# Software-pipelined second normalisation of the dense pass across edge chunks, and a bfloat16 three-part bias matmul

A Trainium2 kernel in raw Bass, reviewed for correctness before it was run.

## The reference

~~~python
import numpy as np
import jax
import jax.numpy as jnp
def _softmax(x, axis=-1):
    return jax.nn.softmax(x, axis=axis)
def _gelu(x):
    return jax.nn.gelu(x, approximate=True)
def _silu(x):
    return jax.nn.silu(x)
def _sigmoid(x):
    return jax.nn.sigmoid(x)
def _layernorm(x, axis=-1, eps=1e-05):
    m = jnp.mean(x, axis=axis, keepdims=True)
    v = jnp.var(x, axis=axis, keepdims=True)
    return (x - m) / jnp.sqrt(v + eps)
def _scatter_add(tgt, idx, src, axis=0):
    return tgt.at[idx].add(src)
def _segment_sum(src, seg, n):
    return jax.ops.segment_sum(src, seg, n)
kernel_name = 'mk_gnn_resnorm_d2_gnn_r64_8f3bf7'
def setup_inputs(seed: int=0):
    np.random.seed(seed)
    _w = jnp.asarray
    def _rec_inputs():
        import jax
        import jax.numpy as jnp
        _gk = jax.random.key(seed)
        x = -0.0005121 + 1.001 * jax.random.normal(jax.random.fold_in(_gk, 1), (100000, 32), jnp.float32)
        src = jax.random.randint(jax.random.fold_in(_gk, 2), (25000,), 0, 100000, jnp.int32)
        dst = jax.random.randint(jax.random.fold_in(_gk, 3), (25000,), 0, 100000, jnp.int32)
        _o = jnp.argsort(dst, stable=True)
        src = src[_o]
        dst = dst[_o]
        edge_attr_4 = 0.000398945 + 1.00003 * jax.random.normal(jax.random.fold_in(_gk, 11), (25000, 4), jnp.float32)
        edge_weight = jax.random.uniform(jax.random.fold_in(_gk, 13), (25000,), jnp.float32, 0.0, 1)
        return (x, src, dst, edge_attr_4, edge_weight)
    x, src, dst, edge_attr_4, edge_weight = _rec_inputs()
    def _L0_gnn_setup():
        import jax, jax.numpy as jnp
        import numpy as np
        N_NODES = 100000
        N_EDGES = 25000
        IN_DIM = 32
        HID = 64
        OUT_DIM = 32
        EDGE_DIM = 4
        key = jax.random.key(seed)
        ks = jax.random.split(key, 12)
        x = jax.random.normal(ks[0], (N_NODES, IN_DIM), dtype=jnp.float32)
        edge_index = jax.random.randint(ks[1], (2, N_EDGES), 0, N_NODES, dtype=jnp.int32)
        edge_attr = jax.random.normal(ks[2], (N_EDGES, EDGE_DIM), dtype=jnp.float32)
        def lin(k, fan_in, fan_out):
            kw, kb = jax.random.split(k)
            bound = 1.0 / np.sqrt(fan_in)
            W = jax.random.uniform(kw, (fan_in, fan_out), minval=-bound, maxval=bound, dtype=jnp.float32)
            b = jax.random.uniform(kb, (fan_out,), minval=-bound, maxval=bound, dtype=jnp.float32)
            return (W, b)
        W1, b1 = lin(ks[3], 2 * IN_DIM, HID)
        W2, b2 = lin(ks[4], HID, 2 * HID)
        W3, b3 = lin(ks[5], 2 * HID, HID)
        W4, b4 = lin(ks[6], HID, OUT_DIM)
        return {'x': x, 'edge_index': edge_index, 'edge_attr': edge_attr, 'W1': W1, 'b1': b1, 'W2': W2, 'b2': b2, 'W3': W3, 'b3': b3, 'W4': W4, 'b4': b4}
    _L0_gnn_all = _L0_gnn_setup()
    _L0_gnn_in = {k: v for k, v in _L0_gnn_all.items() if k in ('W1', 'b1', 'W2', 'b2', 'W3', 'b3', 'W4', 'b4')}
    del _L0_gnn_all
    def _L1_gnn_setup():
        import jax, jax.numpy as jnp
        import numpy as np
        N_NODES = 100000
        N_EDGES = 50000
        D_IN = 32
        D_OUT = 32
        K = 3
        key = jax.random.key(seed)
        k1, k2, k3, k4 = jax.random.split(key, 4)
        x = jax.random.normal(k1, (N_NODES, D_IN), dtype=jnp.float32)
        edge_index = jax.random.randint(k2, (2, N_EDGES), 0, N_NODES, dtype=jnp.int32)
        edge_weight = jax.random.uniform(k3, (N_EDGES,), dtype=jnp.float32)
        W = jax.random.normal(k4, (K, D_IN, D_OUT), dtype=jnp.float32) * 0.1
        b = jnp.zeros((D_OUT,), dtype=jnp.float32)
        return {'x': x, 'edge_index': edge_index, 'edge_weight': edge_weight, 'W': W, 'b': b}
    _L1_gnn_all = _L1_gnn_setup()
    _L1_gnn_in = {k: v for k, v in _L1_gnn_all.items() if k in ('W', 'b')}
    del _L1_gnn_all
    return {'x': x, 'src': src, 'dst': dst, 'edge_attr_4': edge_attr_4, 'edge_weight': edge_weight, 'L0_gnn_W1': _L0_gnn_in['W1'], 'L0_gnn_b1': _L0_gnn_in['b1'], 'L0_gnn_W2': _L0_gnn_in['W2'], 'L0_gnn_b2': _L0_gnn_in['b2'], 'L0_gnn_W3': _L0_gnn_in['W3'], 'L0_gnn_b3': _L0_gnn_in['b3'], 'L0_gnn_W4': _L0_gnn_in['W4'], 'L0_gnn_b4': _L0_gnn_in['b4'], 'L1_gnn_W': _L1_gnn_in['W'], 'L1_gnn_b': _L1_gnn_in['b']}
def reference(x, src, dst, edge_attr_4, edge_weight, L0_gnn_W1, L0_gnn_b1, L0_gnn_W2, L0_gnn_b2, L0_gnn_W3, L0_gnn_b3, L0_gnn_W4, L0_gnn_b4, L1_gnn_W, L1_gnn_b):
    import jax
    import jax.numpy as jnp
    def _L0_gnn_ref(x, edge_index, edge_attr, W1, b1, W2, b2, W3, b3, W4, b4):
        import jax, jax.numpy as jnp
        import numpy as np
        N_NODES = 100000
        N_EDGES = 25000
        IN_DIM = 32
        HID = 64
        OUT_DIM = 32
        EDGE_DIM = 4
        j_idx = edge_index[0]
        i_idx = edge_index[1]
        x_j = x[j_idx]
        x_i = x[i_idx]
        msg = jnp.concatenate([x_i, x_j - x_i], axis=-1)
        h = jax.nn.relu(msg @ W1 + b1)
        h = jax.nn.relu(h @ W2 + b2)
        h = jax.nn.relu(h @ W3 + b3)
        m = h @ W4 + b4
        s = jax.ops.segment_sum(m, i_idx, num_segments=N_NODES)
        cnt = jax.ops.segment_sum(jnp.ones((m.shape[0],), m.dtype), i_idx, num_segments=N_NODES)
        return s / jnp.maximum(cnt, 1.0)[:, None]
    def _L1_gnn_ref(x, edge_index, edge_weight, W, b):
        import jax, jax.numpy as jnp
        import numpy as np
        N_NODES = 100000
        N_EDGES = 50000
        D_IN = 32
        D_OUT = 32
        K = 3
        src, dst = (edge_index[0], edge_index[1])
        n = x.shape[0]
        deg = jax.ops.segment_sum(edge_weight, dst, num_segments=n)
        dinv = jnp.where(deg > 0, jax.lax.rsqrt(jnp.maximum(deg, 1e-12)), 0.0)
        w_hat = -dinv[dst] * edge_weight * dinv[src]
        def prop(v):
            return jax.ops.segment_sum(w_hat[:, None] * v[src], dst, num_segments=n)
        Tx0 = x
        Tx1 = prop(Tx0)
        out = Tx0 @ W[0] + Tx1 @ W[1]
        Tx2 = 2.0 * prop(Tx1) - Tx0
        out = out + Tx2 @ W[2]
        out = out + b
        return jax.nn.relu(out)
    edge_index = jnp.stack([src, dst])
    x = _layernorm(x + _L0_gnn_ref(x, edge_index, edge_attr_4, L0_gnn_W1, L0_gnn_b1, L0_gnn_W2, L0_gnn_b2, L0_gnn_W3, L0_gnn_b3, L0_gnn_W4, L0_gnn_b4), axis=-1)
    x = _layernorm(x + _L1_gnn_ref(x, edge_index, edge_weight, L1_gnn_W, L1_gnn_b), axis=-1)
    return x
_drawn_inputs = setup_inputs
def setup_inputs(seed=0):
    import zlib
    import numpy as np
    out = dict(_drawn_inputs(seed))
    spreads = {'L1_gnn_b': (0.0, 0.1)}
    factors = {'L0_gnn_W1': 4.203,
     'L0_gnn_b1': 8.0,
     'L0_gnn_W2': 3.705,
     'L0_gnn_b2': 8.0,
     'L0_gnn_W3': 3.205,
     'L0_gnn_b3': 5.2,
     'L0_gnn_b4': 4.045}
    for name, (base, spread) in spreads.items():
        noise = np.random.default_rng([zlib.crc32(name.encode()), seed]).standard_normal(out[name].shape)
        drawn = base * np.exp(spread * noise) if base else spread * noise
        out[name] = jnp.asarray(drawn.astype(out[name].dtype))
    for name, factor in factors.items():
        out[name] = (out[name] * factor).astype(out[name].dtype)
    return out
~~~

## The kernel before

This version passed the check below.

Parts that the change does not touch are left out, as marked.

~~~python
from contextlib import ExitStack
import concourse.bass as bass
from concourse import mybir
ALU = mybir.AluOpType
ACT = mybir.ActivationFunctionType
AX = mybir.AxisListType.X
F32 = mybir.dt.float32
I32 = mybir.dt.int32
F16 = mybir.dt.float16
P = 128
BIG = 1 << 20
PAD = (1 << 17) - 4
EPS = 1e-5
OFF = 2
def build(nc, x, src, dst, edge_weight, W1, b1, W2, b2, W3, b3, W4, b4, Wc, bc, out):
    N, D = x.shape
    E = src.shape[0]
    H1, H2, H3 = W1.shape[1], W2.shape[1], W3.shape[1]
    C = 14
    T = -(-E // (P * 2 * C)) * 2 * C
    LOOPS = T // (2 * C)
    FULL, REM = E // T, E % T
    PAIRS = [4, 3]
    UNITS = C // 2
    C2 = 2 * C
    R = 60
    NK = 13
    TAILP, TAILR = 40, 4
    assert P * R * NK + TAILP * TAILR == N and 2 * D == H1 and sum(PAIRS) == UNITS
    BANKS = [4, 4, 4, 3]
    FBANKS = [4, 4, 4, 2]
    RT32 = float(D) ** 0.5
    B_BOTH = LOOPS - 1
    C_BOTH = NK - B_BOTH - 2
    ctx = ExitStack()
    with ctx:
        def sb(name, shape, dt=F32):
            return ctx.enter_context(nc.sbuf_tensor(name, shape, dt))
        def sem(name):
            return ctx.enter_context(nc.semaphore(name))
        dst_x = sb("dst_x", [P, T + 2], I32)
        dst_up = sb("dst_up", [P, T], I32)
        src_i = sb("src_i", [P, T], I32)
# ... lines 44 to 72 left out
        S = sb("S", [P, T, D])
# ... lines 74 to 97 left out
        b2c = sb("b2c", [P, 1])
        b3c = sb("b3c", [P, 1])
        b4r = sb("b4r", [P, D])
        ident = sb("ident", [P, P])
        ident16 = sb("ident16", [P, P], F16)
        wd = sb("wd", [P, P])
        wd2 = sb("wd2", [P, P])
        wf = sb("wf", [P, D])
        wf2 = sb("wf2", [D, D])
        brow = sb("brow", [1, 512])
        onerow = sb("onerow", [1, P])
        tails = sb("tails", [P, D])
        spans = sb("spans", [P, D])
        rstd = sb("rstd", [P, T])
        tailT = sb("tailT", [D, P])
        spanT = sb("spanT", [D, P])
        carT = sb("carT", [D, P])
        car = sb("car", [P, 4, D])
        carc = sb("carc", [P, D])
        xin = sb("xin", [P, R, D])
        x1d = sb("x1d", [P, R, D])
        sqd = sb("sqd", [P, R, D])
        rd = sb("rd", [P, R, D])
        od = sb("od", [P, R, D])
        x1T = sb("x1T", [P, 2, 512])
        st = sb("st", [P, 8, R])
        Z = [a[:, :, :].rearrange("p r f -> p (r f)")[:, 0:C * 4 * D].rearrange("p (t f) -> p t f", f=4 * D)
             for a in (xin, x1d)]
        ZT = sb("ZT", [P, 2, 512])
        sqf = sb("sqf", [P, C2, D])
        bank = [ctx.enter_context(nc.psum_tensor(f"bank{i}", [P, 512], F32)) for i in range(8)]
# ... lines 129 to 132 left out
        x1T_ps = [bank[0], bank[1]]
        hd_ps = [bank[2], bank[3]]
        ZT_ps = [bank[4], bank[5]]
        hf_ps = bank[7]
        y1_dram = nc.dram_tensor("y1_by_slot", [P * T, D], F32, kind="Internal").ap()
        y2_dram = nc.dram_tensor("y2_by_slot", [P * T, D], F32, kind="Internal").ap()
# ... lines 139 to 235 left out
        NODE_DMAS, EDGE_DMAS = 4, 5
        WT_DMAS = 32
        block = ctx.enter_context(nc.Block())
        @block.sync
        def _(sp):
# ... lines 241 to 252 left out
            sp.dma_start(dst_up[1:P, :], edge_rows(dst, 0, 0, FULL, T)).then_inc(s_edges, 16)
            with nc.allow_non_contiguous_dma(reason="one neighbour for each partition"):
                sp.dma_start(dst_x[1:P, 0:1], edge_rows(dst, 0, 0, FULL, T)[:, T - 1:T]).then_inc(s_edges, 16)
                sp.dma_start(dst_x[0:FULL - 1, T + 1:T + 2],
# ... lines 257 to 270 left out
            wt(b2c[:, :], b2.rearrange("(p o) -> p o", o=1))
            wt(b4r[:, :], b4.rearrange("(o f) -> o f", o=1).broadcast_to([P, D]))
            for g in range(4):
                h = g * D
                wt(wd[h:h + D, h:h + D], Wc[0])
                wt(wd2[h:h + D, h:h + D], Wc[2])
            wt(wf[0:D, :], Wc[0])
            wt(wf2[:, :], Wc[2])
            wt(wf[D:2 * D, :], Wc[1])
            wt(wf[2 * D:3 * D, :], Wc[2])
            wt(wf[3 * D:3 * D + 1, :], bc.rearrange("(o f) -> o f", o=1))
            wt(brow.rearrange("o (r f) -> o r f", f=D),
               bc.rearrange("(o r f) -> o r f", o=1, r=1).broadcast_to([1, 512 // D, D]))
            sp.dma_start(xin[:, :, :], x_d[:, 0:R, :]).then_inc(s_xin, 16)
            with sp.Fori(0, LOOPS) as i:
                need(sp, v_y1, i + 1)
                sp.dma_start(y1_st[:, bass.ds(i * C2, C2), :], T1[:, bass.ds(i * C2, C2), :]).then_inc(s_y1, 16)
            def dense_io(k):
                need(sp, v_dxc, k + 1)
                sp.dma_start(xin[:, :, :], x_d[:, bass.ds(k * R + R, R), :]).then_inc(s_xin, 16)
                need(sp, v_od, k + 1)
                sp.dma_start(out_d[:, bass.ds(k * R, R), :], od[:, :, :]).then_inc(s_od, 16)
                sp.wait_ge(s_od, (k + 1) * 16)
                sp.sem_inc(o_od)
            with sp.Fori(0, LOOPS) as k:
                dense_io(k)
            with sp.Fori(0, LOOPS) as i:
                need(sp, v_y2, i + 1)
                sp.dma_start(y2_st[:, bass.ds(i * C2, C2), :], T1[:, bass.ds(i * C2, C2), :]).then_inc(s_y2, 16)
            with sp.Fori(LOOPS, NK - 1) as k:
                dense_io(k)
            need(sp, v_dxc, NK)
            sp.dma_start(xin[0:TAILP, 0:TAILR, :], x_tail).then_inc(s_xin, 16)
            need(sp, v_od, NK)
            sp.dma_start(out_d[:, (NK - 1) * R:NK * R, :], od[:, :, :]).then_inc(s_od, 16)
            sp.wait_ge(s_od, 16 * NK)
            sp.sem_inc(o_od)
            need(sp, v_od, NK + 1)
            sp.dma_start(out_tail, od[0:TAILP, 0:TAILR, :]).then_inc(s_od, 16)
            sp.wait_ge(s_od, 16 * (NK + 1))
            with sp.Fori(0, LOOPS) as i:
                for s in range(2):
                    sp.wait_ge(s_sc[s], (i + 1) * (16 * C))
                    sp.sem_inc(o_sc)
        @block.gpsimd
        def _(pool):
            pool.sem_inc(p_idx, OFF)
            pool.sem_inc(p_corr, OFF)
            top_node = pool.to_reg(N - 1)
            top_slot = pool.to_reg(P * T - 1)
            nc.gpsimd.memset(ident[:, :], 0.0).then_inc(p_id, 1)
            pool.wait_ge(p_id, 1)
            nc.gpsimd.affine_select(out=ident[:, :], in_=ident[:, :], compare_op=ALU.not_equal, fill=1.0,
                                    base=0, pattern=[[-1, P]], channel_multiplier=1).then_inc(p_id, 1)
            def rows(s, ring, table, idx, k, top, done):
                nc.gpsimd.indirect_dma_start(
                    out=ring, out_offset=None, in_=table,
                    in_offset=bass.IndirectOffsetOnAxis(ap=idx[:, s, k:k + 1], axis=0),
                    bounds_check=top, oob_is_err=False).then_inc(done, 16)
            pool.wait_ge(s_nodes, 16 * NODE_DMAS)
            pool.wait_ge(v_rings, 2)
            with pool.Fori(0, LOOPS) as i:
                for s in range(2):
                    c = i * 2 + s
                    need(pool, a_xd, c - 1)
                    nc.gpsimd.tensor_copy(di_ring[:, s, :], dst_x[:, bass.ds(c * C + 1, C)]).then_inc(p_idx, 1)
                    nc.gpsimd.tensor_copy(si_ring[:, s, :], src_i[:, bass.ds(c * C, C)]).then_inc(p_idx, 1)
                    need(pool, p_idx, c * 2 + 2)
                    pool.sem_inc(p_begun)
                    for k in range(C):
                        rows(s, x_ring[:, s, k, 0:D], x[:, :], di_ring, k, top_node, s_gx[s])
# ... lines 342 to 348 left out
            for stage, (stored, table) in enumerate(((s_y1, y1_dram), (s_y2, y2_dram))):
                pool.wait_ge(stored, 16 * LOOPS)
                with pool.Fori(0, LOOPS) as i:
                    for s in range(2):
                        c = i * 2 + s + stage * 2 * LOOPS
                        need(pool, v_y, c - 1)
                        nc.gpsimd.tensor_copy(si_ring[:, s, :], slot_i[:, bass.ds((i * 2 + s) * C, C)]).then_inc(p_idx, 1)
                        need(pool, p_idx, c + 4 * LOOPS + 1)
                        pool.sem_inc(p_begun)
                        for k in range(C):
                            rows(s, y_ring[:, s, k, :], table[:, :], si_ring, k, top_slot, s_gy[s])
            pool.wait_ge(s_od, 16 * (NK + 1))
            with pool.Fori(0, LOOPS) as i:
                for s in range(2):
                    c = i * 2 + s
                    need(pool, o_sc, c - 1)
                    nc.gpsimd.tensor_copy(di_ring[:, s, :], scat_i[:, bass.ds(c * C, C)]).then_inc(p_idx, 1)
                    need(pool, p_idx, c + 8 * LOOPS + 1)
                    need(pool, v_o, c + 1)
                    pool.sem_inc(p_begun)
                    for k in range(C):
                        nc.gpsimd.indirect_dma_start(
                            out=out[:, :], out_offset=bass.IndirectOffsetOnAxis(ap=di_ring[:, s, k:k + 1], axis=0),
                            in_=o_ring[:, s, k, :], in_offset=None,
                            bounds_check=top_node, oob_is_err=False).then_inc(s_sc[s], 16)
            for s in range(2):
                pool.wait_ge(s_sc[s], 16 * C * LOOPS)
        @block.tensor
        def _(pe):
# ... lines 378 to 388 left out
            pe.wait_ge(v_diag, 1)
            pe.matmul(dq_ps[:, 0:P], ones[:, 0:P], diag[:, :], start=True, stop=True).then_inc(t_d0, 1)
            carry(0)
            pe.wait_ge(v_wts, 1)
# ... lines 393 to 417 left out
            def mlp_1(c, v):
                n = PAIRS[v] * P
                need(pe, a_xT, c * 2 + v + 1)
                need(pe, a_h1, c * 2 + v)
                pe.matmul(h1_ps[:, 0:n], w1s[:, :], xT[:, 0:n], start=True, stop=True).then_inc(t_h1, 1)
            def mlp_2(c, v):
                n = PAIRS[v] * P
                need(pe, a_h1, c * 2 + v + 1)
                for g in range(2):
                    need(pe, a_h2, c * 4 + 2 * v + g - 1)
                    pe.matmul(h2_ps[g][:, 0:n], w2s[:, g, :], h1[:, 0:n], start=True, stop=True).then_inc(t_h2, 1)
            def mlp_3(c, v):
                n = PAIRS[v] * P
# ... lines 431 to 471 left out
            def dense(k, banks, pn, w0):
                def turn(b):
                    need(pe, a_dT, w0 + b - 1)
                    for g in range(banks[b]):
                        r = 4 * (g + sum(banks[0:b]))
                        ins = pe.transpose(x1T_ps[b % 2][:, g * P:g * P + pn],
                                           x1d[0:pn, r:r + 4, :].rearrange("p a b -> p (a b)"),
                                           ident[0:pn, 0:pn])
                    ins.then_inc(t_dT, 1)
                need(pe, v_dx1, k + 1)
                turn(0)
                for b in range(len(banks)):
                    if b + 1 < len(banks):
                        turn(b + 1)
                    n = banks[b]
                    need(pe, a_dT, w0 + b + 1)
                    need(pe, v_dh, w0 + b - 1)
                    pe.matmul(hd_ps[b % 2][0:pn, 0:n * P], onerow[:, 0:pn], brow[:, 0:n * P], start=True, stop=False,
                              skip_group_check=True)
                    for g in range(n):
                        ins = pe.matmul(hd_ps[b % 2][0:pn, g * P:(g + 1) * P], x1T[:, b % 2, g * P:g * P + pn],
                                        wd[:, :], start=False, stop=(g == n - 1), skip_group_check=True)
                    ins.then_inc(t_dh, 1)
            with pe.Fori(0, B_BOTH + 1) as k:
                dense(k, BANKS, P, k * 4)
            carry(2)
            with pe.Fori(B_BOTH + 1, NK) as k:
                dense(k, BANKS, P, k * 4)
            dense(NK, [1], TAILP, NK * 4)
            carry(3)
            with pe.Fori(0, LOOPS) as i:
                for s in range(2):
                    c = i * 2 + s
                    need(pe, v_z, c + 1)
                    need(pe, a_z, c + 1)
                    need(pe, v_fh, c)
# ... lines 508 to 513 left out
                    for b in range(4):
# ... lines 515 to 517 left out
                        for g in range(FBANKS[b]):
                            t = g + 4 * b
                            ins = pe.matmul(hf_ps[:, t * D:(t + 1) * D], ZT[:, b % 2, g * P:(g + 1) * P], wf[:, :],
                                            start=True, stop=True)
                        ins.then_inc(t_hf, 1)
        @block.scalar
        def _(act):
            for q in (a_leT, a_xT, a_h1, a_h2, a_h3, a_xd, a_sq, a_dsq, a_dT, a_dsq2, a_z, a_ZT, a_fsq,
                      a_sd, a_dsd, a_dsd2, a_fsd, a_mk, a_S):
                act.sem_inc(q, OFF)
            act.wait_ge(v_deg, 1)
            nc.scalar.activation(dinv[:, :], dinv[:, :], ACT.Sqrt).then_inc(a_deg, 1)
            act.wait_ge(s_wts, 16 * WT_DMAS)
            act.wait_ge(v_fill, 9)
            def deviation(ss, n, pn=P):
                return nc.scalar.activation(st[0:pn, ss, 0:n], st[0:pn, ss, 0:n], ACT.Sqrt, bias=epsc[0:pn, 0:1])
            def look(c, u, s):
# ... lines 535 to 554 left out
            def relu_3(c, v):
# ... lines 556 to 558 left out
                nc.scalar.activation(h3[:, 0:n], h3_ps[:, 0:n], ACT.Relu, bias=b3c[:, 0:1]).then_inc(a_h3, 1)
            def spread_mask(c, stage):
                need(act, v_scan, c + stage * 2 * LOOPS)
                nc.scalar.copy(mk[:, :, 1:C + 1],
                               cont[:, bass.ds(c * C, C)].rearrange("p (o t) -> p o t", o=1)
                               .broadcast_to([P, D, C])).then_inc(a_mk, 1)
            def keep_sums(c, stage):
                need(act, v_scan, c + stage * 2 * LOOPS + 1)
                o = (S, T1)[stage - 1]
                nc.scalar.copy(o[:, bass.ds(c * C, C), :],
                               sc_out[:, :, 1:C + 1].rearrange("p f t -> p t f")).then_inc(a_S, 1)
            act.wait_ge(v_const, 1)
            with act.Fori(0, LOOPS) as i:
                for s in range(2):
                    c = i * 2 + s
# ... lines 574 to 579 left out
                    x_T(c, 1)
                    nc.scalar.copy(X1[:, bass.ds(c * C, C), :], x_ring[:, s, :, 0:D]).then_inc(a_xd, 1)
                    look(c, 3, s)
                    relu_3(c, 0)
                    relu_1(c, 1)
                    look(c, 4, s)
                    spread_mask(c, 0)
                    relu_2(c, 1)
                    look(c, 5, s)
                    relu_3(c, 1)
                    look(c, 6, s)
            def square(i):
                need(act, v_xc, i + 1)
                need(act, v_ss, i)
                nc.scalar.activation(sqf[:, :, :], X1[:, bass.ds(i * C2, C2), :], ACT.Square).then_inc(a_sq, 1)
            def deviate(i):
                need(act, v_ss, i + 1)
                deviation(1, C2).then_inc(a_sd, 1)
            with act.Fori(0, LOOPS) as i:
                square(i)
                deviate(i)
            def dense_1(k, pn=P, rn=R):
                need(act, v_dxc, k + 1)
                nc.scalar.activation(sqd[0:pn, 0:rn, :], x1d[0:pn, 0:rn, :], ACT.Square).then_inc(a_dsq, 1)
            def dense_2(k, w0, pn=P, rn=R, banks=BANKS):
                need(act, v_dss, k + 1)
                deviation(4, rn, pn).then_inc(a_dsd, 1)
                for b, n in enumerate(banks):
                    need(act, t_dT, w0 + b + 1)
                    need(act, t_dh, w0 + b - 1)
                    m = n * P if pn == P else pn
                    nc.scalar.copy(x1T[:, b % 2, 0:m], x1T_ps[b % 2][:, 0:m]).then_inc(a_dT, 1)
            def dense_3(k, pn=P, rn=R):
                need(act, v_dxc2, k + 1)
                nc.scalar.activation(sqd[0:pn, 0:rn, :], rd[0:pn, 0:rn, :], ACT.Square).then_inc(a_dsq2, 1)
                need(act, v_dss2, k + 1)
                deviation(4, rn, pn).then_inc(a_dsd2, 1)
            def both(i, k, stage):
                spread_mask(i * 2, stage)
                dense_1(k)
                keep_sums(i * 2, stage)
                spread_mask(i * 2 + 1, stage)
                dense_2(k, k * 4)
                keep_sums(i * 2 + 1, stage)
                dense_3(k)
            def alone(c, stage):
                spread_mask(c, stage)
                keep_sums(c, stage)
            dense_1(0)
            dense_2(0, 0)
            dense_3(0)
            with act.Fori(0, B_BOTH) as i:
                both(i, i + 1, 1)
            for c in range(2 * B_BOTH, 2 * LOOPS):
                alone(c, 1)
            dense_1(B_BOTH + 1)
            dense_2(B_BOTH + 1, 4 * (B_BOTH + 1))
            dense_3(B_BOTH + 1)
            act.wait_ge(s_y2, 16 * LOOPS)
            with act.Fori(0, C_BOTH) as i:
                both(i, i + (B_BOTH + 2), 2)
            dense_1(NK, TAILP, TAILR)
            dense_2(NK, NK * 4, TAILP, TAILR, [1])
            dense_3(NK, TAILP, TAILR)
            for c in range(2 * C_BOTH, 2 * LOOPS):
                alone(c, 2)
            def z_part(c, s):
                nc.scalar.copy(Z[s][:, :, 0:D], X1[:, bass.ds(c * C, C), :]).then_inc(a_z, 1)
            act.wait_ge(v_const, 3)
            z_part(0, 0)
            def finish(c, s, more=True):
                for b, n in enumerate(FBANKS):
                    need(act, t_ZT, c * 4 + b + 1)
                    need(act, t_hf, c * 4 + b - 1)
                    nc.scalar.copy(ZT[:, b % 2, 0:n * P], ZT_ps[b % 2][:, 0:n * P]).then_inc(a_ZT, 1)
                if more:
                    z_part(c + 1, 1 - s)
                need(act, v_fxc, c + 1)
                nc.scalar.activation(sqf[:, 0:C, :], corr[:, 0:C, :], ACT.Square).then_inc(a_fsq, 1)
                need(act, v_fss, c + 1)
                deviation(7, C).then_inc(a_fsd, 1)
            with act.Fori(0, LOOPS - 1) as i:
                finish(i * 2, 0)
                finish(i * 2 + 1, 1)
            finish(2 * LOOPS - 2, 0)
            finish(2 * LOOPS - 1, 1, more=False)
        @block.vector
        def _(dve):
            for q in (v_le, v_cnt, v_m, v_y, v_xc, v_y1, v_y2, v_dxc, v_dx1, v_dh, v_dxc2, v_od, v_z,
                      v_fh, v_fxc, v_o, v_step, v_ss, v_dss, v_dss2, v_fss,
                      v_scan, v_x1):
                dve.sem_inc(q, OFF)
            class Steps:
                def __init__(self, base):
                    self.base, self.n = base, 0
                def done(self, ins):
                    self.n += 1
                    ins.then_inc(v_step, 1)
                def seen(self):
                    need(dve, v_step, self.base + self.n)
                def link(self, ins):
                    self.done(ins)
                    self.seen()
            at = Steps(0)
            link = at.link
            dve.memset(dst_x[:, :], PAD).then_inc(v_pad, 1)
# ... lines 686 to 697 left out
            dve.memset(wf[:, :], 0.0).then_inc(v_fill, 1)
            dve.memset(epsc[:, :], D * EPS).then_inc(v_fill, 1)
            dve.memset(ones[:, :], 1.0)
            dve.memset(zeros[:, :], 0.0)
            dve.memset(onerow[:, :], 1.0)
            dve.memset(src4[:, :], 0.0)
            dve.memset(sc_out[:, :, :], 0.0)
            dve.memset(mk[:, :, :], 0.0).then_inc(v_const, 1)
            dve.memset(carT[:, :], 0.0)
            link(dve.memset(tails[:, :], 0.0))
            dve.wait_ge(s_nodes, 16 * NODE_DMAS)
            dve.wait_ge(s_edges, 16 * EDGE_DMAS)
            dve.tensor_scalar(dst1[:, :], dst_x[:, :], 1.0, None, ALU.add)
            dve.tensor_scalar(src4[:, 0:T], src_i[:, :], 1.0, 0.25, ALU.add, ALU.mult)
            link(dve.tensor_scalar(tmp[:, :], dst_up[:, :], 1.0, None, ALU.add))
            dve.wait_ge(p_id, 2)
            dve.tensor_copy(ident16[:, :], ident[:, :])
            dve.tensor_scalar(diag[:, :], ident[:, :], dst1[:, 1:2], 0.25, ALU.mult, ALU.mult).then_inc(v_diag, 1)
            link(dve.tensor_tensor(d_diff[:, :], dst1[:, 1:T + 1], tmp[:, :], ALU.subtract))
            link(dve.tensor_scalar(d_delta[:, 0, :], d_diff[:, :], 0.25, None, ALU.mult))
            dve.scalar_tensor_tensor(out=d_delta[:, 1, :], in0=d_diff[:, :], scalar=0.25, in1=d_delta[:, 0, :],
                                     op0=ALU.mult, op1=ALU.subtract)
            dve.tensor_tensor(cont[:, :], dst1[:, 0:T], dst1[:, 1:T + 1], ALU.is_equal)
            link(dve.tensor_tensor(last[:, :], dst1[:, 1:T + 1], dst1[:, 2:T + 2], ALU.not_equal))
# ... lines 722 to 727 left out
            def carry(k, at):
                if k == 0:
                    dve.tensor_copy(tails[:, 0:1], cnt[:, T - 1:T])
                    dve.tensor_copy(tails[:, 1:2], deg[:, T - 1:T])
                    dve.tensor_copy(spans[:, :], pre[:, T - 1:T].broadcast_to([P, D])).then_inc(v_tail, 1)
                else:
                    dve.tensor_copy(tails[:, :], sc_out[:, :, C]).then_inc(v_tail, 1)
                dve.wait_ge(t_tail, k + 1)
# ... lines 736 to 754 left out
            dve.tensor_tensor(prer[:, :], pre[:, :], rcnt[:, :], ALU.mult)
            link(dve.tensor_tensor(dinv[:, :], dinv[:, :], tmp[:, :], ALU.mult))
            dve.tensor_scalar(ndinv[:, :], dinv[:, :], -1.0, None, ALU.mult)
            dve.tensor_scalar(n2dinv[:, :], dinv[:, :], -2.0, None, ALU.mult)
            link(dve.scalar_tensor_tensor(out=ndinv2[:, :], in0=dinv[:, :], scalar=-1.0, in1=dinv[:, :],
                                          op0=ALU.mult, op1=ALU.mult))
            dve.wait_ge(s_wts, 16 * WT_DMAS)
            dve.tensor_tensor(w1s[:, :], w1s[:, :], w1b[:, :], ALU.subtract)
            dve.tensor_tensor(wd[:, :], wd[:, :], wd2[:, :], ALU.subtract)
            dve.tensor_tensor(wf[0:D, :], wf[0:D, :], wf2[:, :], ALU.subtract).then_inc(v_wts, 1)
            def compare(c, u, s):
                U, b = c * UNITS + u, (s + u) % 2
                need(dve, t_leT, U - 1)
                for j in range(2):
                    t = c * C + (2 * u + j)
                    ins = dve.tensor_scalar(le[:, b, j, :], d_first[:, :], src4[:, bass.ds(t, 1)], 0.0,
                                            ALU.is_le, ALU.add, accum_out=above[:, bass.ds(t, 1)])
                ins.then_inc(v_le, 1)
            def count(c, u):
                U = c * UNITS + u
                need(dve, t_dq, U + 1)
                need(dve, v_cnt, U)
                for j in range(2):
                    t = c * C + (2 * u + j)
                    dve.tensor_scalar(hits[:, 2 * j, :], dq_ps[:, j * T:(j + 1) * T], src4[:, bass.ds(t, 1)], 0.0,
                                      ALU.is_le, ALU.add, accum_out=below[:, bass.ds(t, 1)])
                    ins = dve.tensor_scalar(hits[:, 2 * j + 1, :], dq_ps[:, j * T:(j + 1) * T], src4[:, bass.ds(t, 1)], 0.0,
                                            ALU.is_equal, ALU.add, accum_out=same[:, bass.ds(t, 1)])
                ins.then_inc(v_cnt, 1)
            def scan(at, c, stage):
                g = c + stage * 2 * LOOPS
                at.link(dve.tensor_copy(sc_in[:, :, 0], sc_out[:, :, C]))
                need(dve, a_mk, g + 1)
                if stage:
                    need(dve, a_S, g - 2 * LOOPS)
                dve.tensor_tensor_scan(sc_out[:, :, :].rearrange("p f t -> p (f t)"),
# ... lines 791 to 835 left out
            at.link(dve.memset(sc_out[:, :, C], 0.0))
            def norm_sum(at, rows, k, n, pn=P):
                at.link(dve.tensor_reduce(st[0:pn, k, 0:n], rows, AX, ALU.add))
            def centre(o, rows, k, n, pn=P):
                return dve.scalar_tensor_tensor(out=o, in0=over_f(st[0:pn, k, 0:n], n), scalar=-1.0 / D, in1=rows,
                                                op0=ALU.mult, op1=ALU.add)
            def norm_squares(sq, k, n, pn=P):
                return dve.tensor_reduce(st[0:pn, k, 0:n], sq, AX, ALU.add)
            def scaled(o, rows, k, n, pn=P):
                return dve.scalar_tensor_tensor(out=o, in0=rows, scalar=RT32, in1=over_f(st[0:pn, k, 0:n], n),
                                                op0=ALU.mult, op1=ALU.mult)
            def invert(at, k, n, pn=P):
                at.link(dve.reciprocal(st[0:pn, k, 0:n], st[0:pn, k, 0:n]))
            base = end_A + at.n
            def add_carry(i):
                Xc = X1[:, bass.ds(i * C2, C2), :]
                need(dve, p_corr, i + 1)
                dve.tensor_tensor(Xc, Xc, T1[:, bass.ds(i * C2, C2), :], ALU.add).then_inc(v_xc, 1)
            def make_y1(i, at):
                cols = bass.ds(i * C2, C2)
# ... lines 856 to 865 left out
            add_carry(0)
            with dve.Fori(0, LOOPS - 1) as i:
                add_carry(i + 1)
                at = Steps(i * 2 + base)
                make_y1(i, at)
            base += 2 * (LOOPS - 1)
            at = Steps(base)
            make_y1(LOOPS - 1, at)
            need(dve, v_y1, LOOPS)
            with dve.Fori(0, LOOPS) as i:
                cols = bass.ds(i * C2, C2)
                dve.scalar_tensor_tensor(out=X1[:, cols, :], in0=X1[:, cols, :], scalar=RT32,
                                         in1=over_f(rstd[:, cols], C2), op0=ALU.mult, op1=ALU.mult).then_inc(v_x1, 1)
            base += at.n
            def weigh(at, c, s, i, stage):
                dve.wait_ge(s_gy[s], (i + (1 + (stage - 1) * LOOPS)) * (16 * C))
                need(dve, v_scan, c + stage * 2 * LOOPS)
                dve.tensor_tensor(sc_in[:, :, 1:C + 1], y_ring[:, s, :, :].rearrange("p t f -> p f t"),
                                  w_eff[:, bass.ds(c * C, C)].rearrange("p (o t) -> p o t", o=1)
                                  .broadcast_to([P, D, C]), ALU.mult).then_inc(v_y, 1)
                scan(at, c, stage)
                if stage == 1:
                    cols = bass.ds(c * C, C)
                    at.done(dve.tensor_tensor(T1[:, cols, :], sums, over_f(ndinv2[:, cols], C), ALU.mult))
            def dense_a(at, k, pn=P, rn=R):
                dve.wait_ge(s_xin, (k + 1) * 16)
                norm_sum(at, xin[0:pn, 0:rn, :], 3, rn, pn)
                centre(x1d[0:pn, 0:rn, :], xin[0:pn, 0:rn, :], 3, rn, pn).then_inc(v_dxc, 1)
            def dense_b(at, k, pn=P, rn=R):
                need(dve, a_dsq, k + 1)
                norm_squares(sqd[0:pn, 0:rn, :], 4, rn, pn).then_inc(v_dss, 1)
                need(dve, a_dsd, k + 1)
                invert(at, 4, rn, pn)
                scaled(x1d[0:pn, 0:rn, :], x1d[0:pn, 0:rn, :], 4, rn, pn).then_inc(v_dx1, 1)
            def dense_c(at, k, w0, pn=P, rn=R, banks=BANKS):
                need(dve, v_dx1, k + 1)
                for b, n in enumerate(banks):
                    need(dve, t_dh, w0 + b + 1)
                    r = 4 * sum(banks[0:b])
                    rows = x1d[0:pn, r:r + 4 * n, :]
                    dve.scalar_tensor_tensor(
                        out=rd[0:pn, r:r + 4 * n, :].rearrange("p a b -> p (a b)"),
                        in0=hd_ps[b % 2][0:pn, 0:n * P], scalar=0.0,
                        in1=rows.rearrange("p a b -> p (a b)"), op0=ALU.max, op1=ALU.add).then_inc(v_dh, 1)
                need(dve, v_dh, w0 + len(banks))
                norm_sum(at, rd[0:pn, 0:rn, :], 3, rn, pn)
                centre(rd[0:pn, 0:rn, :], rd[0:pn, 0:rn, :], 3, rn, pn).then_inc(v_dxc2, 1)
                need(dve, a_dsq2, k + 1)
                norm_squares(sqd[0:pn, 0:rn, :], 4, rn, pn).then_inc(v_dss2, 1)
                need(dve, a_dsd2, k + 1)
                invert(at, 4, rn, pn)
                need(dve, o_od, k)
                scaled(od[0:pn, 0:rn, :], rd[0:pn, 0:rn, :], 4, rn, pn).then_inc(v_od, 1)
            def both(at, i, k, stage):
                dense_a(at, k)
                weigh(at, i * 2, 0, i, stage)
                dense_b(at, k)
                weigh(at, i * 2 + 1, 1, i, stage)
                dense_c(at, k, k * 4)
            at = Steps(base)
            dense_a(at, 0)
            dense_b(at, 0)
            dense_c(at, 0, 0)
            base += at.n
            K_B = 8
            with dve.Fori(0, B_BOTH) as i:
                at = Steps(i * K_B + base)
                both(at, i, i + 1, 1)
                assert at.n == K_B, at.n
            base += K_B * B_BOTH
            at = Steps(base)
            for c in range(2 * B_BOTH, 2 * LOOPS):
                weigh(at, c, c % 2, c // 2, 1)
            carry(2, at)
            at.link(dve.tensor_tensor(prer[:, :], pre[:, :], ndinv2[:, :], ALU.mult))
            base += at.n
            with dve.Fori(0, LOOPS) as i:
                at = Steps(i + base)
                cols = bass.ds(i * C2, C2)
                need(dve, v_y2, i)
                at.link(dve.tensor_tensor(corr[:, :, :], over_f(prer[:, cols], C2), over_t(car[:, 2, :], C2), ALU.mult))
                dve.tensor_tensor(T1[:, cols, :], T1[:, cols, :], corr[:, :, :], ALU.add).then_inc(v_y2, 1)
            base += LOOPS
            at = Steps(base)
            need(dve, a_S, 2 * LOOPS)
            at.link(dve.memset(sc_out[:, :, C], 0.0))
            dense_a(at, B_BOTH + 1)
            dense_b(at, B_BOTH + 1)
            dense_c(at, B_BOTH + 1, 4 * (B_BOTH + 1))
            base += at.n
            K_C = 6
            with dve.Fori(0, C_BOTH) as i:
                at = Steps(i * K_C + base)
                both(at, i, i + (B_BOTH + 2), 2)
                assert at.n == K_C, at.n
            base += K_C * C_BOTH
            at = Steps(base)
            dense_a(at, NK, TAILP, TAILR)
            dense_b(at, NK, TAILP, TAILR)
            dense_c(at, NK, NK * 4, TAILP, TAILR, [1])
            need(dve, v_od, NK + 1)
            for z in Z:
                at.link(dve.memset(z[:, :, 3 * D:4 * D], 0.0))
                dve.memset(z[:, :, 3 * D:3 * D + 1], 1.0).then_inc(v_const, 1)
            for c in range(2 * C_BOTH, 2 * LOOPS):
                weigh(at, c, c % 2, c // 2, 2)
            carry(3, at)
            base += at.n
            def z_rows(at, c, s):
                cols = bass.ds(c * C, C)
                zr = cz[:, 0:C, :]
                need(dve, v_z, c)
                at.link(dve.tensor_tensor(zr, over_f(pre[:, cols], C), over_t(car[:, 2, :], C), ALU.mult))
                at.link(dve.tensor_tensor(zr, S[:, cols, :], zr, ALU.add))
                at.link(dve.tensor_tensor(Z[s][:, :, D:2 * D], zr, over_f(ndinv[:, cols], C), ALU.mult))
                at.link(dve.tensor_tensor(zr, over_f(pre[:, cols], C), over_t(car[:, 3, :], C), ALU.mult))
                at.link(dve.tensor_tensor(zr, T1[:, cols, :], zr, ALU.add))
                dve.tensor_tensor(Z[s][:, :, 2 * D:3 * D], zr, over_f(n2dinv[:, cols], C), ALU.mult).then_inc(v_z, 1)
            def finish(at, c, s, more=True):
                if more:
                    z_rows(at, c + 1, 1 - s)
                cols = bass.ds(c * C, C)
                cr = corr[:, 0:C, :]
                need(dve, v_o, c)
# ... lines 990 to 993 left out
                need(dve, v_fh, c + 1)
                norm_sum(at, cr, 6, C)
                centre(cr, cr, 6, C).then_inc(v_fxc, 1)
                need(dve, a_fsq, c + 1)
                norm_squares(sqf[:, 0:C, :], 7, C).then_inc(v_fss, 1)
                need(dve, a_fsd, c + 1)
                invert(at, 7, C)
                need(dve, o_sc, c - 1)
                scaled(o_ring[:, s, :, :], cr, 7, C).then_inc(v_o, 1)
            at = Steps(base)
            z_rows(at, 0, 0)
            base += at.n
            K_F = 14
# ... lines 1007 to 1014 left out
_INS = ["x", "src", "dst", "edge_weight", "L0_gnn_W1", "L0_gnn_b1", "L0_gnn_W2", "L0_gnn_b2",
        "L0_gnn_W3", "L0_gnn_b3", "L0_gnn_W4", "L0_gnn_b4", "L1_gnn_W", "L1_gnn_b"]
def kernel(**inputs):
# ... lines 1018 to 1023 left out
    for name in _INS:
        a = _np.ascontiguousarray(inputs[name])
        arrays[f"in_{name}_dram"] = a
        args.append(nc.dram_tensor(f"in_{name}_dram", a.shape, _mybir.dt.from_np(a.dtype), kind="ExternalInput").ap())
    shape = inputs["x"].shape
    o = nc.dram_tensor("out_0_dram", shape, _mybir.dt.float32, kind="ExternalOutput").ap()
# ... lines 1030 to 1033 left out
~~~

## The change

The dense node pass now spreads each block over two trips of the edge-chunk loop. The second layernorm of block `k-1` runs beside the first layernorm of block `k`, and the centring of `k+1` is done early, so VectorE and ScalarE wait less on each other. The squares of the second norm go into `od`, and both norms get their own `st` rows. The fp32 bias matmul becomes one bf16 matmul over 96 rows, with the bias split into three bf16 parts at partitions 0, 32 and 64 so that fp32 accuracy is kept.

~~~diff
--- before.py
+++ after.py
@@ -6,8 +6,9 @@
 AX = mybir.AxisListType.X
 F32 = mybir.dt.float32
 I32 = mybir.dt.int32
 F16 = mybir.dt.float16
+BF16 = mybir.dt.bfloat16
 P = 128
 BIG = 1 << 20
 PAD = (1 << 17) - 4
 EPS = 1e-5
@@ -28,11 +29,12 @@
     TAILP, TAILR = 40, 4
     assert P * R * NK + TAILP * TAILR == N and 2 * D == H1 and sum(PAIRS) == UNITS
     BANKS = [4, 4, 4, 3]
     FBANKS = [4, 4, 4, 2]
+    BROWS = 96
     RT32 = float(D) ** 0.5
     B_BOTH = LOOPS - 1
-    C_BOTH = NK - B_BOTH - 2
+    C_BOTH = NK - B_BOTH - 1
     ctx = ExitStack()
     with ctx:
         def sb(name, shape, dt=F32):
             return ctx.enter_context(nc.sbuf_tensor(name, shape, dt))
@@ -103,10 +105,12 @@
         wd = sb("wd", [P, P])
         wd2 = sb("wd2", [P, P])
         wf = sb("wf", [P, D])
         wf2 = sb("wf2", [D, D])
-        brow = sb("brow", [1, 512])
-        onerow = sb("onerow", [1, P])
+        brow = sb("brow", [BROWS, 512])
+        b_near = sb("b_near", [BROWS, 512], BF16)
+        b_parts = sb("b_parts", [BROWS, 512], BF16)
+        onerow = sb("onerow", [BROWS, P], BF16)
         tails = sb("tails", [P, D])
         spans = sb("spans", [P, D])
         rstd = sb("rstd", [P, T])
         tailT = sb("tailT", [D, P])
@@ -279,33 +283,35 @@
             wt(wf[D:2 * D, :], Wc[1])
             wt(wf[2 * D:3 * D, :], Wc[2])
             wt(wf[3 * D:3 * D + 1, :], bc.rearrange("(o f) -> o f", o=1))
             wt(brow.rearrange("o (r f) -> o r f", f=D),
-               bc.rearrange("(o r f) -> o r f", o=1, r=1).broadcast_to([1, 512 // D, D]))
+               bc.rearrange("(o r f) -> o r f", o=1, r=1).broadcast_to([BROWS, 512 // D, D]))
             sp.dma_start(xin[:, :, :], x_d[:, 0:R, :]).then_inc(s_xin, 16)
             with sp.Fori(0, LOOPS) as i:
                 need(sp, v_y1, i + 1)
                 sp.dma_start(y1_st[:, bass.ds(i * C2, C2), :], T1[:, bass.ds(i * C2, C2), :]).then_inc(s_y1, 16)
-            def dense_io(k):
-                need(sp, v_dxc, k + 1)
-                sp.dma_start(xin[:, :, :], x_d[:, bass.ds(k * R + R, R), :]).then_inc(s_xin, 16)
+            def load(k):
+                need(sp, v_dxc, k)
+                sp.dma_start(xin[:, :, :], x_d[:, bass.ds(k * R, R), :]).then_inc(s_xin, 16)
+            def store(k):
                 need(sp, v_od, k + 1)
                 sp.dma_start(out_d[:, bass.ds(k * R, R), :], od[:, :, :]).then_inc(s_od, 16)
                 sp.wait_ge(s_od, (k + 1) * 16)
                 sp.sem_inc(o_od)
-            with sp.Fori(0, LOOPS) as k:
-                dense_io(k)
+            load(1)
+            with sp.Fori(1, LOOPS) as k:
+                load(k + 1)
+                store(k - 1)
             with sp.Fori(0, LOOPS) as i:
                 need(sp, v_y2, i + 1)
                 sp.dma_start(y2_st[:, bass.ds(i * C2, C2), :], T1[:, bass.ds(i * C2, C2), :]).then_inc(s_y2, 16)
             with sp.Fori(LOOPS, NK - 1) as k:
-                dense_io(k)
+                load(k + 1)
+                store(k - 1)
             need(sp, v_dxc, NK)
             sp.dma_start(xin[0:TAILP, 0:TAILR, :], x_tail).then_inc(s_xin, 16)
-            need(sp, v_od, NK)
-            sp.dma_start(out_d[:, (NK - 1) * R:NK * R, :], od[:, :, :]).then_inc(s_od, 16)
-            sp.wait_ge(s_od, 16 * NK)
-            sp.sem_inc(o_od)
+            store(NK - 2)
+            store(NK - 1)
             need(sp, v_od, NK + 1)
             sp.dma_start(out_tail, od[0:TAILP, 0:TAILR, :]).then_inc(s_od, 16)
             sp.wait_ge(s_od, 16 * (NK + 1))
             with sp.Fori(0, LOOPS) as i:
@@ -485,18 +491,18 @@
                         turn(b + 1)
                     n = banks[b]
                     need(pe, a_dT, w0 + b + 1)
                     need(pe, v_dh, w0 + b - 1)
-                    pe.matmul(hd_ps[b % 2][0:pn, 0:n * P], onerow[:, 0:pn], brow[:, 0:n * P], start=True, stop=False,
+                    pe.matmul(hd_ps[b % 2][0:pn, 0:n * P], onerow[:, 0:pn], b_parts[:, 0:n * P], start=True, stop=False,
                               skip_group_check=True)
                     for g in range(n):
                         ins = pe.matmul(hd_ps[b % 2][0:pn, g * P:(g + 1) * P], x1T[:, b % 2, g * P:g * P + pn],
                                         wd[:, :], start=False, stop=(g == n - 1), skip_group_check=True)
                     ins.then_inc(t_dh, 1)
-            with pe.Fori(0, B_BOTH + 1) as k:
+            with pe.Fori(0, B_BOTH) as k:
                 dense(k, BANKS, P, k * 4)
             carry(2)
-            with pe.Fori(B_BOTH + 1, NK) as k:
+            with pe.Fori(B_BOTH, NK) as k:
                 dense(k, BANKS, P, k * 4)
             dense(NK, [1], TAILP, NK * 4)
             carry(3)
             with pe.Fori(0, LOOPS) as i:
@@ -597,53 +603,65 @@
                 deviation(1, C2).then_inc(a_sd, 1)
             with act.Fori(0, LOOPS) as i:
                 square(i)
                 deviate(i)
-            def dense_1(k, pn=P, rn=R):
+            def square_1(k, pn=P, rn=R):
                 need(act, v_dxc, k + 1)
                 nc.scalar.activation(sqd[0:pn, 0:rn, :], x1d[0:pn, 0:rn, :], ACT.Square).then_inc(a_dsq, 1)
-            def dense_2(k, w0, pn=P, rn=R, banks=BANKS):
+            def deviate_1(k, pn=P, rn=R):
                 need(act, v_dss, k + 1)
                 deviation(4, rn, pn).then_inc(a_dsd, 1)
+            def move_x1T(w0, pn=P, banks=BANKS):
                 for b, n in enumerate(banks):
                     need(act, t_dT, w0 + b + 1)
                     need(act, t_dh, w0 + b - 1)
                     m = n * P if pn == P else pn
                     nc.scalar.copy(x1T[:, b % 2, 0:m], x1T_ps[b % 2][:, 0:m]).then_inc(a_dT, 1)
-            def dense_3(k, pn=P, rn=R):
+            def square_2(k, pn=P, rn=R):
                 need(act, v_dxc2, k + 1)
-                nc.scalar.activation(sqd[0:pn, 0:rn, :], rd[0:pn, 0:rn, :], ACT.Square).then_inc(a_dsq2, 1)
+                need(act, o_od, k)
+                nc.scalar.activation(od[0:pn, 0:rn, :], rd[0:pn, 0:rn, :], ACT.Square).then_inc(a_dsq2, 1)
+            def deviate_2(k, pn=P, rn=R):
                 need(act, v_dss2, k + 1)
-                deviation(4, rn, pn).then_inc(a_dsd2, 1)
-            def both(i, k, stage):
+                deviation(5, rn, pn).then_inc(a_dsd2, 1)
+            def both(i, k, stage, after=True):
                 spread_mask(i * 2, stage)
-                dense_1(k)
+                if after:
+                    square_2(k - 1)
+                square_1(k)
                 keep_sums(i * 2, stage)
                 spread_mask(i * 2 + 1, stage)
-                dense_2(k, k * 4)
+                deviate_1(k)
+                if after:
+                    deviate_2(k - 1)
+                move_x1T(k * 4)
                 keep_sums(i * 2 + 1, stage)
-                dense_3(k)
-            def alone(c, stage):
-                spread_mask(c, stage)
-                keep_sums(c, stage)
-            dense_1(0)
-            dense_2(0, 0)
-            dense_3(0)
-            with act.Fori(0, B_BOTH) as i:
-                both(i, i + 1, 1)
-            for c in range(2 * B_BOTH, 2 * LOOPS):
-                alone(c, 1)
-            dense_1(B_BOTH + 1)
-            dense_2(B_BOTH + 1, 4 * (B_BOTH + 1))
-            dense_3(B_BOTH + 1)
+            both(0, 0, 1, after=False)
+            with act.Fori(1, B_BOTH) as i:
+                both(i, i, 1)
+            spread_mask(2 * LOOPS - 2, 1)
+            square_2(B_BOTH - 1)
+            square_1(B_BOTH)
+            keep_sums(2 * LOOPS - 2, 1)
+            spread_mask(2 * LOOPS - 1, 1)
+            deviate_2(B_BOTH - 1)
+            keep_sums(2 * LOOPS - 1, 1)
+            deviate_1(B_BOTH)
+            move_x1T(B_BOTH * 4)
             act.wait_ge(s_y2, 16 * LOOPS)
             with act.Fori(0, C_BOTH) as i:
-                both(i, i + (B_BOTH + 2), 2)
-            dense_1(NK, TAILP, TAILR)
-            dense_2(NK, NK * 4, TAILP, TAILR, [1])
-            dense_3(NK, TAILP, TAILR)
-            for c in range(2 * C_BOTH, 2 * LOOPS):
-                alone(c, 2)
+                both(i, i + (B_BOTH + 1), 2)
+            spread_mask(2 * LOOPS - 2, 2)
+            square_2(NK - 1)
+            square_1(NK, TAILP, TAILR)
+            keep_sums(2 * LOOPS - 2, 2)
+            deviate_1(NK, TAILP, TAILR)
+            deviate_2(NK - 1)
+            move_x1T(NK * 4, TAILP, [1])
+            square_2(NK, TAILP, TAILR)
+            deviate_2(NK, TAILP, TAILR)
+            spread_mask(2 * LOOPS - 1, 2)
+            keep_sums(2 * LOOPS - 1, 2)
             def z_part(c, s):
                 nc.scalar.copy(Z[s][:, :, 0:D], X1[:, bass.ds(c * C, C), :]).then_inc(a_z, 1)
             act.wait_ge(v_const, 3)
             z_part(0, 0)
@@ -703,8 +721,9 @@
             dve.memset(src4[:, :], 0.0)
             dve.memset(sc_out[:, :, :], 0.0)
             dve.memset(mk[:, :, :], 0.0).then_inc(v_const, 1)
             dve.memset(carT[:, :], 0.0)
+            dve.memset(b_parts[:, :], 0.0)
             link(dve.memset(tails[:, :], 0.0))
             dve.wait_ge(s_nodes, 16 * NODE_DMAS)
             dve.wait_ge(s_edges, 16 * EDGE_DMAS)
             dve.tensor_scalar(dst1[:, :], dst_x[:, :], 1.0, None, ALU.add)
@@ -760,8 +779,15 @@
                                           op0=ALU.mult, op1=ALU.mult))
             dve.wait_ge(s_wts, 16 * WT_DMAS)
             dve.tensor_tensor(w1s[:, :], w1s[:, :], w1b[:, :], ALU.subtract)
             dve.tensor_tensor(wd[:, :], wd[:, :], wd2[:, :], ALU.subtract)
+            dve.tensor_copy(b_parts[0:1, :], brow[0:1, :])
+            link(dve.tensor_copy(b_near[:, :], brow[:, :]))
+            link(dve.tensor_tensor(brow[:, :], brow[:, :], b_near[:, :], ALU.subtract))
+            dve.tensor_copy(b_parts[32:33, :], brow[32:33, :])
+            link(dve.tensor_copy(b_near[:, :], brow[:, :]))
+            link(dve.tensor_tensor(brow[:, :], brow[:, :], b_near[:, :], ALU.subtract))
+            dve.tensor_copy(b_parts[64:65, :], brow[64:65, :])
             dve.tensor_tensor(wf[0:D, :], wf[0:D, :], wf2[:, :], ALU.subtract).then_inc(v_wts, 1)
             def compare(c, u, s):
                 U, b = c * UNITS + u, (s + u) % 2
                 need(dve, t_leT, U - 1)
@@ -886,20 +912,22 @@
                 scan(at, c, stage)
                 if stage == 1:
                     cols = bass.ds(c * C, C)
                     at.done(dve.tensor_tensor(T1[:, cols, :], sums, over_f(ndinv2[:, cols], C), ALU.mult))
-            def dense_a(at, k, pn=P, rn=R):
+            def dense_centre(at, k, pn=P, rn=R):
                 dve.wait_ge(s_xin, (k + 1) * 16)
                 norm_sum(at, xin[0:pn, 0:rn, :], 3, rn, pn)
                 centre(x1d[0:pn, 0:rn, :], xin[0:pn, 0:rn, :], 3, rn, pn).then_inc(v_dxc, 1)
-            def dense_b(at, k, pn=P, rn=R):
+            def dense_squares_1(k, pn=P, rn=R):
                 need(dve, a_dsq, k + 1)
                 norm_squares(sqd[0:pn, 0:rn, :], 4, rn, pn).then_inc(v_dss, 1)
+            def dense_x1(at, k, pn=P, rn=R):
                 need(dve, a_dsd, k + 1)
                 invert(at, 4, rn, pn)
                 scaled(x1d[0:pn, 0:rn, :], x1d[0:pn, 0:rn, :], 4, rn, pn).then_inc(v_dx1, 1)
-            def dense_c(at, k, w0, pn=P, rn=R, banks=BANKS):
+            def dense_sum(at, k, w0, pn=P, rn=R, banks=BANKS):
                 need(dve, v_dx1, k + 1)
+                need(dve, v_od, k)
                 for b, n in enumerate(banks):
                     need(dve, t_dh, w0 + b + 1)
                     r = 4 * sum(banks[0:b])
                     rows = x1d[0:pn, r:r + 4 * n, :]
@@ -907,36 +935,46 @@
                         out=rd[0:pn, r:r + 4 * n, :].rearrange("p a b -> p (a b)"),
                         in0=hd_ps[b % 2][0:pn, 0:n * P], scalar=0.0,
                         in1=rows.rearrange("p a b -> p (a b)"), op0=ALU.max, op1=ALU.add).then_inc(v_dh, 1)
                 need(dve, v_dh, w0 + len(banks))
-                norm_sum(at, rd[0:pn, 0:rn, :], 3, rn, pn)
-                centre(rd[0:pn, 0:rn, :], rd[0:pn, 0:rn, :], 3, rn, pn).then_inc(v_dxc2, 1)
+                norm_sum(at, rd[0:pn, 0:rn, :], 2, rn, pn)
+                centre(rd[0:pn, 0:rn, :], rd[0:pn, 0:rn, :], 2, rn, pn).then_inc(v_dxc2, 1)
+            def dense_squares_2(k, pn=P, rn=R):
                 need(dve, a_dsq2, k + 1)
-                norm_squares(sqd[0:pn, 0:rn, :], 4, rn, pn).then_inc(v_dss2, 1)
+                norm_squares(od[0:pn, 0:rn, :], 5, rn, pn).then_inc(v_dss2, 1)
+            def dense_out(at, k, pn=P, rn=R):
                 need(dve, a_dsd2, k + 1)
-                invert(at, 4, rn, pn)
-                need(dve, o_od, k)
-                scaled(od[0:pn, 0:rn, :], rd[0:pn, 0:rn, :], 4, rn, pn).then_inc(v_od, 1)
-            def both(at, i, k, stage):
-                dense_a(at, k)
+                invert(at, 5, rn, pn)
+                scaled(od[0:pn, 0:rn, :], rd[0:pn, 0:rn, :], 5, rn, pn).then_inc(v_od, 1)
+            def both(at, i, k, stage, after=True, more=True):
                 weigh(at, i * 2, 0, i, stage)
-                dense_b(at, k)
+                dense_squares_1(k)
+                if after:
+                    dense_squares_2(k - 1)
+                dense_x1(at, k)
+                if after:
+                    dense_out(at, k - 1)
                 weigh(at, i * 2 + 1, 1, i, stage)
-                dense_c(at, k, k * 4)
+                dense_sum(at, k, k * 4)
+                if more:
+                    dense_centre(at, k + 1)
+                else:
+                    dense_centre(at, k + 1, TAILP, TAILR)
             at = Steps(base)
-            dense_a(at, 0)
-            dense_b(at, 0)
-            dense_c(at, 0, 0)
+            dense_centre(at, 0)
+            both(at, 0, 0, 1, after=False)
             base += at.n
             K_B = 8
-            with dve.Fori(0, B_BOTH) as i:
-                at = Steps(i * K_B + base)
-                both(at, i, i + 1, 1)
+            with dve.Fori(1, B_BOTH) as i:
+                at = Steps((i - 1) * K_B + base)
+                both(at, i, i, 1)
                 assert at.n == K_B, at.n
-            base += K_B * B_BOTH
+            base += K_B * (B_BOTH - 1)
             at = Steps(base)
-            for c in range(2 * B_BOTH, 2 * LOOPS):
-                weigh(at, c, c % 2, c // 2, 1)
+            weigh(at, 2 * LOOPS - 2, 0, LOOPS - 1, 1)
+            dense_squares_2(B_BOTH - 1)
+            dense_out(at, B_BOTH - 1)
+            weigh(at, 2 * LOOPS - 1, 1, LOOPS - 1, 1)
             carry(2, at)
             at.link(dve.tensor_tensor(prer[:, :], pre[:, :], ndinv2[:, :], ALU.mult))
             base += at.n
             with dve.Fori(0, LOOPS) as i:
@@ -948,28 +986,34 @@
             base += LOOPS
             at = Steps(base)
             need(dve, a_S, 2 * LOOPS)
             at.link(dve.memset(sc_out[:, :, C], 0.0))
-            dense_a(at, B_BOTH + 1)
-            dense_b(at, B_BOTH + 1)
-            dense_c(at, B_BOTH + 1, 4 * (B_BOTH + 1))
+            dense_squares_1(B_BOTH)
+            dense_x1(at, B_BOTH)
+            dense_sum(at, B_BOTH, 4 * B_BOTH)
+            dense_centre(at, B_BOTH + 1)
             base += at.n
             K_C = 6
-            with dve.Fori(0, C_BOTH) as i:
+            with dve.Fori(0, C_BOTH - 1) as i:
                 at = Steps(i * K_C + base)
-                both(at, i, i + (B_BOTH + 2), 2)
+                both(at, i, i + (B_BOTH + 1), 2)
                 assert at.n == K_C, at.n
-            base += K_C * C_BOTH
+            base += K_C * (C_BOTH - 1)
             at = Steps(base)
-            dense_a(at, NK, TAILP, TAILR)
-            dense_b(at, NK, TAILP, TAILR)
-            dense_c(at, NK, NK * 4, TAILP, TAILR, [1])
+            both(at, C_BOTH - 1, NK - 1, 2, more=False)
+            weigh(at, 2 * LOOPS - 2, 0, LOOPS - 1, 2)
+            dense_squares_1(NK, TAILP, TAILR)
+            dense_squares_2(NK - 1)
+            dense_x1(at, NK, TAILP, TAILR)
+            dense_out(at, NK - 1)
+            dense_sum(at, NK, NK * 4, TAILP, TAILR, [1])
+            dense_squares_2(NK, TAILP, TAILR)
+            dense_out(at, NK, TAILP, TAILR)
             need(dve, v_od, NK + 1)
             for z in Z:
                 at.link(dve.memset(z[:, :, 3 * D:4 * D], 0.0))
                 dve.memset(z[:, :, 3 * D:3 * D + 1], 1.0).then_inc(v_const, 1)
-            for c in range(2 * C_BOTH, 2 * LOOPS):
-                weigh(at, c, c % 2, c // 2, 2)
+            weigh(at, 2 * LOOPS - 1, 1, LOOPS - 1, 2)
             carry(3, at)
             base += at.n
             def z_rows(at, c, s):
                 cols = bass.ds(c * C, C)
~~~

## The check

The check is the build for the chip, then a run in the instruction-level simulator with its race detector on. The run must end, and the outputs must be finite and agree with the reference within bounds. The ways it can end:

A. it passes
B. a data race: two accesses to the same memory (SBUF, PSUM or DRAM) that nothing orders, a PSUM bank conflict among them
C. a semaphore race: a wait that different increments can meet, or an increment or clear that is not ordered with a wait and can change what the wait sees
D. deadlock or hang: instructions wait on each other for ever, whether the build finds the cycle, the simulator stops, or the run times out
E. NaN or inf turns up in an output or on the way
F. wrong values: finite, but they differ from the reference by more than the check allows
G. a read of memory that was never written or still holds another tile's data, or an access out of bounds
H. the build refuses the kernel: no space, an operand or instruction that the hardware rules do not allow, or a check of the builder such as low-precision accumulation
I. the chip stops the program with an error

## The review, before the run

Constants: T=196, LOOPS=7, NK=13, B_BOTH=6, C_BOTH=6. Blocks 0..12 are full and block 13 is the tail.

**Block coverage.**
- VectorE stage 1 runs `both` for k=0, then for 1..5. Block 6 runs alone between the stages.
- VectorE stage 2 runs k=7..11 in the loop, then k=12 with `more=False`, then the tail.
- ScalarE covers 0, 1..5, 6, 7..12, 13.
- TensorE covers 0..5, `carry(2)`, 6..12, 13.
- Bank bases `k*4` agree on all three engines (24 for block 6, 52 for the tail).

**SP.**
- `load(1)`, then loads 2..7 with stores 0..5, then the y2 stores, then loads 8..12 with stores 6..10. The tail load, `store(11)`, `store(12)` and the tail store follow.
- That gives 14 loads and 14 stores, matching `16 * (NK + 1)`.
- `load(7)` needs `v_dxc` 7, which comes from the `dense_centre` of block 6 in trip 5.
- `store(5)` needs `v_od` 6, from the stage 1 tail, so the y2 stores cannot starve.
- The tail load needs `v_dxc` 13, from the trip with k=11. VectorE first needs that load at the end of the k=12 trip.

**`od`.** ScalarE writes squares after `need(act, o_od, k)`, so store k-1 has landed. VectorE reads them after `a_dsq2` and overwrites them after `a_dsd2`, which follows `v_dss2`. The `o_od` wait removed from VectorE is inherited through `a_dsq2`. The tail needs `o_od` 13, which `store(NK - 1)` gives after `v_od` 13.

**`rd`.** `dense_sum` waits `need(dve, v_od, k)`, so `dense_out(k-1)` has finished reading. ScalarE's read closed with `a_dsq2`.

**`x1d`, `xin`, `sqd`.**
- `dense_centre(k+1)` overwrites `x1d` only after all `t_dh` and `v_dh` of block k. The transposes, the ScalarE square and the adds are therefore done.
- `xin` is reloaded behind `v_dxc`.
- `sqd` is rewritten after ScalarE saw `v_dss` in `deviate_1`.

**`st`.** Rows 3 and 4 serve the first norm, rows 2 and 5 the second. The overlapping halves share no row.

**Cycle between ScalarE and VectorE.**
- ScalarE's `move_x1T` stands before `keep_sums(2i+1)`.
- `dense_sum` follows `weigh(2i+1)`, whose scan needs only `a_mk` of 2i+1 and `a_S` of 2i. Both are issued earlier, so there is no cycle.
- In the stage 1 tail, `deviate_2(5)` needs only `v_dss2` 6, which follows scan 12. `deviate_1(6)` comes after both `keep_sums`, while VectorE waits `a_S` 14 before `dense_squares_1(6)`.
- In the final tail, `spread_mask(13)` follows `deviate_2(13)`, and VectorE's last `weigh` also comes after it.

**Step counts.** A stage 1 trip has 2+2 from `weigh` plus four links, which is 8. A stage 2 trip has 1+1+4, which is 6. `(i - 1) * K_B + base` with `base += K_B * (B_BOTH - 1)` matches five trips. The four new setup links add to the same `Steps` object.

**Bias.**
- `b_parts` is zeroed before a linked instruction, and `brow` is loaded on all 96 rows.
- Each round, subtraction and reuse of `b_near` is linked. `v_wts` follows all of it in VectorE order.
- Row starts 0, 32 and 64 are legal. K=96 is no stranger than the K=40 transposes already used.
- Three bf16 parts carry about 24 bits, and accumulation is fp32 in PSUM. As the Trainium skill's "PSUM — Partial Sum Buffer" says, the first matmul clears the bank's written bits and the later ones add. The bias matmul still covers every column used.

**Space.** `brow` already cost 2 KiB per partition. The two bf16 buffers add 2 KiB and `onerow` shrinks by 256 B.

**Least trusted place.** The parts not shown: total SBUF use, any other use of `onerow` (now bf16 on 96 rows), and how `end_A` is derived from the step count. After those comes the `od` and `o_od` handoff at the tail, which closes on the numbers above.

A 87%, B 4%, C 1%, D 3%, E 0.5%, F 1.5%, G 0.5%, H 2%, I 0.5%.

Forecast: A

## The result

The version passed the check.

## Which parts matter

Each of these was run through the same check:

- the change without its part at lines 601 to 707 (from `def dense_1(k, pn=P, rn=R):`) of the kernel before: deadlocked ("DeadlockException: Deadlock detected! / simulate(): machine quiescent with 6 timeline(s) still parked — deadlock: /   core 0 I-1495: parked on SemWait { wait: SyncWait { sync_type: semaphore, id: 129, ant_name: Some("v_dss"), wait_mode: sem_ge_imm, wait_value: Some(3), wait_reg: None }, receive_overhead_ns: 8 }")

## Why

**ScalarE order against VectorE order: shown by the run.** The run put back the old ScalarE program and kept the new VectorE, SP and TensorE programs. It stopped with a wait on `v_dss` for value 3. The queues start at `OFF = 2`, so 3 fits `need(act, v_dss, k + 1)` at k=0, in the old `dense_2(0, 0)`.

In the old ScalarE code that wait stands before the first stage 1 `spread_mask`, which is inside `both(0, 1, 1)`. In the new VectorE code `both(at, 0, 0, 1, after=False)` runs `weigh(at, i * 2, 0, i, stage)` first and `dense_squares_1(k)` after it. The scan inside `weigh` waits on `need(dve, a_mk, g + 1)`. So ScalarE waits for a sum that VectorE issues only after a scan, and that scan waits for a mask that ScalarE issues only after its wait.

The change closes this because block 0 now runs inside ScalarE's `both(0, 0, 1, after=False)`, which begins with `spread_mask(i * 2, stage)`. The message names only the ScalarE waiter; the VectorE half is read from the code. The part left out reaches line 707, so it probably also took out the `b_parts` memset. TensorE reads `b_parts` only after `v_dx1`, which this stop comes before, so the run says nothing about the bias.

**`od` holds squares, then results.** SP raises `o_od` only after `sp.wait_ge(s_od, (k + 1) * 16)`. ScalarE writes the squares after `need(act, o_od, k)`, when stores 0 to k-1 have landed. VectorE then reads `od` after `a_dsq2` and overwrites it after `a_dsd2`. Had the wait stayed only in front of the final `scaled`, the squares could overwrite `od` while a store still read it (not run).

**`rd` outlives a trip.** `dense_out(k-1)` reads `rd` and `st` row 5, and `need(dve, v_od, k)` in `dense_sum` holds the next writer of `rd` until it has finished. Row 5 is rewritten later still. The first norm keeps rows 3 and 4, so the two norms in flight share no row.

**SP stores lag by two.** Stores 0 to 5 come before the `y2` stores. Store 5 needs `v_od` 6, which VectorE gives between the last two stage 1 `weigh` calls. Keeping store 6 there would need `v_od` 7. That comes from `dense_out(6)`, after a stage 2 `weigh` that waits for gathers, and those wait for the `y2` stores: a cycle (not run).

**TensorE's `carry(2)`.** It now follows block 5 and precedes block 6, because VectorE runs `carry(2, at)` before `dense_x1(at, B_BOTH)`. With the old bound `B_BOTH + 1`, TensorE would wait for `v_dx1` of block 6 while VectorE stood at `dve.wait_ge(t_tail, k + 1)` (not run).

**Step counts.** A stage 1 trip still has 8 and a stage 2 trip 6, guarded by `assert at.n == K_B, at.n` and its twin. The loop that starts at 1 uses `Steps((i - 1) * K_B + base)`.

**Bias.** Rows 0, 32 and 64 of `b_parts` hold the rounded bias, its rounded remainder and the rest. All other rows are zeroed, and `onerow` is 1.0 on all 96 rows. Each rounding into `b_near` and each subtraction is linked before the next step reads it. Without the memset, the bias matmul would read rows of `b_parts` that were never written (not run to that point).

**Not settled.** Only one part was left out in a run. The pass shows that the whole holds, not that each wait is needed. The body of `need`, TensorE's `carry` and parts of `scan` are not printed.

## On a chip

A pass in the simulator says nothing of whether the longer pipeline is faster, and no chip run is shown. The bias still relies, as before the change, on the first matmul of each bank clearing the written bits and the later ones adding, which the Trainium skill's "PSUM — Partial Sum Buffer" describes as measured on trn2; this 96-row bf16 use of it has no chip measurement shown.

## The review in hindsight

The forecast of A was right. The deciding step was the walk through "Cycle between ScalarE and VectorE", together with the count of `v_od` and `o_od` over SP's stores and the tail.

There is one real gap. That walk starts at `move_x1T` and, apart from the two tails, treats only the second chunk of a trip: "whose scan needs only `a_mk` of 2i+1 and `a_S` of 2i. Both are issued earlier". It never says that `spread_mask(i * 2, stage)` must also stand ahead of `deviate_1`, because VectorE's first `weigh` now precedes `dense_squares_1`. The first peeled trip, `both(0, 0, 1, after=False)`, is not traced either, and block 0 is where the run without the ScalarE part stopped.

The remark that K=96 is "no stranger than the K=40 transposes" is an analogy rather than a check; the pass covers it.

## What to carry to other kernels

When a software pipeline is shifted by a trip on one engine, write the order of issues and waits of every engine side by side for the first peeled trip, one middle trip and the tail. An old order on one engine against a new order on another can deadlock in the very first trip, as the run with the old ScalarE part did. When a buffer takes on a second writer on another engine, check that the wait for its in-flight store stands before the earliest new write.
